# A change to a kernel

A Trainium2 kernel in raw Bass. Each change is traced through the code before it is run; then its result is given, and at the end why.

## The inputs

From the reference program:

~~~python
kernel_name = 'mk_conv_attn_hybrid_d2_conv_nchw512_r2_e1adaa'
~~~

The reference program's inputs, by name, type and shape:

~~~text
x: float32 [4, 256, 32, 32]
L0_conv_wk: float32 [128, 256]
L0_conv_bk: float32 [128]
L0_conv_wv: float32 [128, 256]
L0_conv_bv: float32 [128]
L0_conv_wq: float32 [128, 256]
L0_conv_bq: float32 [128]
L0_conv_wwg: float32 [128, 128]
L0_conv_bn1_g: float32 [128]
L0_conv_bn1_b: float32 [128]
L0_conv_bn1_m: float32 [128]
L0_conv_bn1_v: float32 [128]
L0_conv_wout: float32 [256, 128]
L0_conv_bout: float32 [256]
L0_conv_bn2_g: float32 [256]
L0_conv_bn2_b: float32 [256]
L0_conv_bn2_m: float32 [256]
L0_conv_bn2_v: float32 [256]
L1_attn_w_qkv: float32 [256, 768]
L1_attn_w_out: float32 [256, 256]
L1_attn_b_out: float32 [256]
L1_ffn_Wr: float32 [256, 8]
L1_ffn_W1: float32 [8, 256, 1024]
L1_ffn_b1: float32 [8, 1024]
L1_ffn_W2: float32 [8, 1024, 256]
L1_ffn_b2: float32 [8, 256]
~~~

## The kernel

This version passes the check below. Parts that the changes do not touch are left out, as marked.

~~~python
from contextlib import ExitStack
import concourse.bass as bass
from concourse import mybir
F32 = mybir.dt.float32
F16 = mybir.dt.float16
I32 = mybir.dt.int32
ALU = mybir.AluOpType
ACT = mybir.ActivationFunctionType
X_AXIS = mybir.AxisListType.X
P = 128
B, C, N = 4, 256, 1024
CC = C // P
NT = N // P
HALF = 512
# ... lines 15 to 19 left out
E, HID = 8, 1024
HC = HID // P
TT = 256
TILES = (2 * B * N) // TT + E - 1
REGION = B * N + TT
TABLE = TILES + 1
# ... lines 26 to 32 left out
MAX_AT = [[((st >= 4), int(st < 4 or st >= 12), (st - (4 if 4 <= st < 12 else 12)) % 16 * 2 + n)
           for n in range(2)] for st in range(16)]
ROW_AT = (4, 12)
PROJECT_AT, STATS_AT, SD_AT, RSTD_AT, NORM_AT, HIGH_AT = (0, 4, 7, 8), (6, 13), 13, 14, (14, 15, 16, 17), (16, 18)
TURN_AT, LOGIT_AT, PICK_AT, GATE_AT, RANK_AT = (18, 20, 22, 23), 24, (24, 26, 28, 29), 30, 30
ROW_USES = 48 + 1
# ... lines 39 to 48 stand in the diff
    def sem(name):
        return ctx.enter_context(nc.semaphore(name))
    def scratch(name, shape, dt):
        return nc.dram_tensor(name, shape, dt, kind="Internal").ap()
    q_hi_d, q_lo_d = scratch("q_hi_d", (B * C, N), F16), scratch("q_lo_d", (B * C, N), F16)
    k_hi_d, k_lo_d = scratch("k_hi_d", (B * C, N), F16), scratch("k_lo_d", (B * C, N), F16)
# ... lines 55 to 62 stand in the diff
            return ctx.enter_context(nc.sbuf_tensor(name, shape, dt))
        WB = sb("WB", [P, E, WE], F16)
        WORK = sb("WORK", [P, 17664], F32)
        PP = [ctx.enter_context(nc.psum_tensor(f"PP{i}", [P, 2 * HALF], F32)) for i in range(4)]
        identf = sb("identf", [P, P], F32)
        ident16 = sb("ident16", [P, P], F16)
        below16 = sb("below16", [P, P], F16)
        ones16 = sb("ones16", [P, P], F16)
        onesf = sb("onesf", [P, D], F32)
        wr16 = sb("wr16", [P, CC, 2, E], F16)
        b1c = sb("b1c", [P, E, HC], F32)
        vec = sb("vec", [P, 32], F32)
        small = sb("small", [P, 8, 8], F32)
        bst = sb("bst", [P, NT, 6], F32)
        mv = sb("mv", [P, NT, 2], F32)
        nmax = sb("nmax", [P, NT], F32)
        rsum = sb("rsum", [P, NT], F32)
        rinv = sb("rinv", [P, NT], F32)
        mxp = sb("mxp", [P, 16, 2], F32)
        mx = sb("mx", [P, 2, 16], F32)
# ... lines 83 to 91 stand in the diff
        cum16 = sb("cum16", [P, NT + 1, E], F16)
        pick16 = sb("pick16", [P, NT, E], F16)
        rt = sb("rt", [P, 7, NT, E], F32)
        rs = sb("rs", [P, 6, NT], F32)
        def word_view(a, n):
            return WORK[:, a:a + n]
        o = [0]
        def take(n):
            o[0] += n
            assert o[0] <= 17664
            return word_view(o[0] - n, n)
        X = take(2048).rearrange("p (c n) -> p c n", c=CC)
        QV = take(2048)
        q_sb, v_sb = QV[:, 0:N], QV[:, N:2 * N]
        kT = take(1024)
        PA = take(3072)
        prob = [PA[:, i * N:(i + 1) * N] for i in range(3)]
        y1 = PA[:, 0:N]
        lnT = PA[:, 0:2048].rearrange("p (c n) -> p c n", c=CC)
        tok = take(2048).rearrange("p (t c) -> p t c", t=NT)
        VT = tok
        QS = take(2048)
        ln = QS.rearrange("p (t c) -> p t c", t=NT)
        qs = QS.bitcast(F16).rearrange("p (u s n) -> p u s n", u=2, s=2)
        stage = take(2048).rearrange("p (u n) -> p u n", u=2)
        kTs = take(384).rearrange("p (u o) -> p u o", u=3)
        wqkv_sb = take(1536).rearrange("p (c n) -> p c n", c=CC)
        wqT = take(256).rearrange("p (c n) -> p c n", c=CC)
        wvT = take(256).rearrange("p (c n) -> p c n", c=CC)
        kwT = take(256).rearrange("p (c n) -> p c n", c=CC)
        woT = take(256).rearrange("p (c n) -> p c n", c=CC)
        kb = take(128)
        bob = take(256)
# ... lines 125 to 131 left out
        QP = take(4096).bitcast(F16).rearrange("p (u f h n) -> p u f h n", u=2, f=2, h=GH)
        VV = [take(1024).rearrange("p (j d) -> p j d", j=NT)]
        KP = [None, take(2048).bitcast(F16).rearrange(stacked, h=GH)]
        OS = take(2048).rearrange("p (g n) -> p g n", g=GROUPS)
        t1 = take(2048).rearrange("p (t c) -> p t c", t=NT)
        VV.append(take(1024).rearrange("p (j d) -> p j d", j=NT))
# ... lines 138 to 156 stand in the diff
        thr = TB[:, 32:48]
        seq, seqc = TB[:, 48:88], TB[:, 88:128]
# ... lines 159 to 173 stand in the diff
        ob = [take(1024).rearrange("p (c n) -> p c n", c=CC) for _ in range(2)]
        def parity(before):
            return before % 2 if isinstance(before, int) else ROW_USES - TAIL_USES
        def shared_bank(k):
            return PP[3][:, (k % 2) * HALF:(k % 2 + 1) * HALF]
        def hidden_bank(k):
            return PP[k // 2 % 2][:, (k % 2) * HALF:(k % 2) * HALF + TT]
        def turned_bank(u):
            return PP[3][:, u * HALF:(u + 1) * HALF].bitcast(F16)
        S = {}
        def s(name):
            if name not in S:
                S[name] = sem(name)
            return S[name]
        for name in ("ld_w ld_x0 ld_x1 x_used pool_const pe_prep dve_prep act_prep mv_prep "
                     "q_made v_made k_made q_kept v_kept k_kept sc_made max_kept exp_kept ks_kept "
                     "av_made y1_kept cv_made cv_kept x1_kept tk_made tk_kept_a tk_kept_v stat_kept "
                     "sd_kept ln_kept lnT_made lnT_kept_a lnT_kept_v qk_made qhi_kept qlo_kept vt_made "
                     "vt_kept_a vt_kept_v res0_kept st_res0 st_v st_q0 st_q1 "
                     "ld_stage0 ld_stage1 scaled split_hi split_lo st_last wts_split "
                     "ld_g0 ld_g1 sum_kept rin_kept rstd_kept ld_nm00 ld_nm01 ld_nm10 ld_nm11 st_made e_kept pv_made nrm_kept "
                     "c_made c_kept nm_kept nmT_made nmr_kept ld_wo ld_res0 pr_made stat1_kept "
# ... lines 196 to 203 stand in the diff
        BO, G2, BB2, M2, V2, S2, BE2 = (10 + 2 * i for i in range(7))
        @block.sync
        def _(sp):
            for name in PLACES.split():
                sp.sem_inc(s(name), FREE)
            col = lambda a: a.rearrange("(p o) -> p o", o=1)
            n_w = 0
            for dst, src in ((wq_raw, wq), (wv_raw, wv), (wk_raw, wk),
# ... lines 212 to 214 left out
                             (bob, b_out.rearrange("(o c) -> o c", o=1).broadcast_to((P, C))),
# ... lines 216 to 228 left out
            def load_x(n, c):
                sp.dma_start(X[:, c], xv[bass.ds(n, 1), :, c, :].rearrange("o p n -> p (o n)"))\
                  .then_inc(s(f"ld_x{c}"), 16)
            def load_q(b, g, par):
                for r, src in enumerate((q_hi_d, q_hi_d, q_lo_d)):
                    part = src[bass.ds(b * C + g * P, P), :].rearrange("(h d) (f n) -> d h f n", d=D, f=2)
# ... lines 235 to 237 left out
            def load_k(b, g, par):
                for r, src in enumerate((k_hi_d, k_lo_d, k_hi_d)):
                    part = src[bass.ds(b * C + g * P, P), :].rearrange("(h d) n -> d h n", d=D)
                    sp.dma_start(KP[par][r * D:(r + 1) * D], part).then_inc(s(f"ld_g{par}"), 16)
            def load_v(b, g, par):
                sp.dma_start(VV[par], v_d[bass.ds(b * N, N), g * P:(g + 1) * P]
# ... lines 244 to 248 left out
            def tokens(b, last):
# ... lines 250 to 253 left out
                else:
                    sp.wait_ge(s("x_used"), 2 * B)
                    for name, n in (("st_v", 16), ("st_q0", 64), ("st_q1", 64)):
# ... lines 257 to 260 left out
                sp.dma_start(res0_d[bass.ds(b * N, N), :].rearrange("(t p) c -> p t c", p=P), tok)\
                  .then_inc(s("st_res0"), 16)
                for u in range(4):
                    sp.wait_ge(s("qlo_kept"), FREE + b * 4 + (u + 1))
                    for k in range(2):
                        dst = qk_d[u // 2][k][bass.ds(b * C + (u % 2) * P, P), :]
# ... lines 267 to 272 left out
                sp.dma_start(v_d[bass.ds(b * N, N), :].rearrange("(t p) c -> p t c", p=P), VT)\
# ... lines 274 to 276 left out
            with sp.Fori(0, B - 1) as b:
# ... lines 278 to 280 left out
            sp.wait_ge(s("st_q0"), FREE + 64 * B)
            sp.wait_ge(s("st_q1"), FREE + 64 * B)
# ... lines 283 to 289 left out
            def store_res1(tail, n):
                sp.wait_ge(s("ln1_kept"), n * 4)
                sp.dma_start(res1_d[bass.ds(tail * N, N), :].rearrange("(t p) c -> p t c", p=P), t1)\
                  .then_inc(s("st_res1"), 16)
            def attend(b, first):
                for g in range(GROUPS):
# ... lines 296 to 298 left out
                    else:
# ... lines 300 to 303 left out
                        sp.sem_inc(s("t1_free"), 1)
                        sp.dma_start(t1, res0_d[bass.ds(b * N, N), :].rearrange("(t p) c -> p t c", p=P))\
# ... lines 306 to 310 left out
            with sp.Fori(1, B) as b:
# ... lines 312 to 315 left out
            sp.dma_start(b2b, b2.rearrange("(o e) c -> o e c", o=1).broadcast_to((P, E, C)))\
# ... lines 317 to 328 left out
            for e in range(E):
                r = sp.value_load(zrow[0:1, e:e + 1], min_val=0, max_val=E * REGION - TT)
                sp.dma_start(list_d[bass.ds(r, TT), :].rearrange("(a p) c -> p a c", p=P), zero)\
                  .then_inc(s("st_zero"), 16)
            sp.wait_ge(s("st_zero"), 16 * E)
# ... lines 334 to 359 stand in the diff
                for f in range(2):
                    sp.wait_ge(s("f_out"), FREE + b * 2 + (f + 1))
                    sp.dma_start(ov[bass.ds(b, 1), :, :, f * HALF:(f + 1) * HALF]
                                 .rearrange("o p c n -> p (o c) n"), ob[f]).then_inc(s(f"st_out{f}"), 16)
            sp.wait_ge(s("st_out0"), FREE + 16 * B)
            sp.wait_ge(s("st_out1"), FREE + 16 * B)
        @block.gpsimd
        def _(pool):
            def one_where(m, op, base):
                pool.affine_select(out=m[:, :], in_=m[:, :], compare_op=op, fill=1.0, base=base,
                                   pattern=[[-1, P]], channel_multiplier=1)
# ... lines 371 to 373 left out
            pool.memset(onesf[:, :], 1.0)
            pool.drain()
            one_where(identf, ALU.not_equal, 0)
            one_where(ident16, ALU.not_equal, 0)
            one_where(below16, ALU.is_ge, 0)
# ... lines 379 to 384 stand in the diff
            for e in [E - 2, E - 1] + list(range(E - 2)):
                for c in range(CC):
                    parts.append((e, w1[e].rearrange("(c p) n -> p c n", p=P)[:, c, :], c * HID, CC * HID))
                for c in range(2):
                    src = w2[e].rearrange("(k p) n -> p k n", p=P)[:, c * 4:c * 4 + 4, :]
                    parts.append((e, src, 2 * CC * HID + c * HID, HC * C))
# ... lines 391 to 397 left out
            for i, (e, _, at, gap) in enumerate(parts):
# ... lines 399 to 406 left out
            def normalise(g, f, n):
                out_at = OS[:, g, f * HALF:(f + 1) * HALF]
                pool.wait_ge(s("rin_kept"), n + 1)
                pool.tensor_tensor(out_at, out_at, rin, ALU.mult).then_inc(s("nrm_kept"), 1)
            def tail_low(n):
                for part in range(2):
                    here = slice(part * NT // 2, (part + 1) * NT // 2)
                    pool.wait_ge(s("hi_kept"), n * 2 + (part - 1))
                    pool.tensor_tensor(rows[:, here, 1, :], ln32[:, here], rows[:, here, 0, :], ALU.subtract)\
                        .then_inc(s("rows_kept"), 1)
# ... lines 417 to 427 stand in the diff
            normalise(0, 0, 0)
            normalise(0, 1, 1)
            normalise(1, 0, 2)
            with pool.Fori(1, B) as b:
# ... lines 432 to 436 left out
                scatter(b)
                scattered(b)
            normalise(1, 1, B * 4 - 1)
            for k in range(B * N // TT):
# ... lines 441 to 466 stand in the diff
            act.activation(vec[:, 24:27], vec[:, 24:27], ACT.Sqrt).then_inc(s("act_prep"), 1)
            act.wait_ge(s("dve_prep"), 2)
            def keep_q(n):
                act.wait_ge(s("q_made"), n + 1)
# ... lines 471 to 474 left out
            def split_weights(b, i):
# ... lines 476 to 479 left out
                hi = WB[:, bass.ds(e, 1), at:at + HID].rearrange("p o n -> p (o n)")
                act.activation(hi, w, ACT.Copy, scale=WSCALE)
                act.activation(w, w, ACT.Copy, scale=WSCALE).then_inc(s("split_hi"), 1)
            def tokens(b, last):
# ... lines 484 to 508 left out
                for u in range(4):
# ... lines 510 to 512 left out
                    act.activation(qs[:, u % 2, 0], PP[(u + 2) % 4][:, :], ACT.Copy,
                                   scale=C ** -0.5 if u < 2 else 1.0).then_inc(s("qhi_kept"), 1)
# ... lines 515 to 522 left out
            with act.Fori(0, B - 1) as b:
# ... lines 524 to 535 left out
            def tail_high(part, n):
                act.wait_ge(s("ln1_kept"), n * 4 + (2 * part - 2))
                if part == 0:
                    act.wait_ge(s("listed"), n)
                here = slice(part * NT // 2, (part + 1) * NT // 2)
                act.activation(rows[:, here, 0, :], ln32[:, here], ACT.Copy).then_inc(s("hi_kept"), 1)
            def keep_sums(g, f, n):
                act.wait_ge(s("pv_made"), n * 8 + (FREE + 8))
                act.wait_ge(s("nrm_kept"), FREE + n)
                act.activation(OS[:, g, f * HALF:(f + 1) * HALF], PP[2][:, 0:HALF], ACT.Copy)
                act.activation(rin, PP[2][:, HALF:2 * HALF], ACT.Copy).then_inc(s("sum_kept"), 1)
# ... lines 547 to 569 left out
            with act.Fori(1, B) as b:
# ... lines 571 to 579 left out
            def gelus(t, u, at):
                e = act.value_load(tile_e[0:1, at], min_val=0, max_val=E - 1)
                for k in range(HC):
                    act.wait_ge(s("h_made"), t * HC + (k + 1))
                    act.activation(hid[u][:, k], hidden_bank(k), ACT.Gelu,
                                   bias=b1c[:, bass.ds(e, 1), k], scale=1.0 / WSCALE)\
                       .then_inc(s("h_kept"), 1)
            gelus(0, 0, slice(0, 1))
            with act.Fori(0, (TILES - 1) // 2) as i:
                for u in (1, 0):
                    act.wait_ge(s("hs_kept"), FREE + i * 8 + (0 if u else 4))
                    gelus(i * 2 + (1 if u else 2), u, bass.ds(i * 2 + (1 if u else 2), 1))
            with act.Fori(0, B) as b:
                for f in range(2):
                    act.wait_ge(s("fT_made"), FREE + b * 2 + (f + 1))
                    act.wait_ge(s(f"st_out{f}"), FREE + b * 16)
                    act.activation(ob[f], PP[f][:, :].rearrange("p (c n) -> p c n", c=CC), ACT.Copy)\
                       .then_inc(s("f_out"), 1)
        @block.tensor
        def _(pe):
            def product(dst, pairs, sem_name=None):
                for n, (lhsT, rhs) in enumerate(pairs):
# ... lines 602 to 606 left out
            for c in range(CC):
                cols = slice(c * P, (c + 1) * P)
# ... lines 609 to 618 left out
            def halves(dst, w, src, sem_name):
                for h in range(2):
                    n = slice(h * HALF, (h + 1) * HALF)
                    product(dst[:, n], [(w(c), src[:, c, n]) for c in range(CC)],
                            sem_name if h else None)
            def project_x(n, first):
                for c in range(CC):
                    pe.wait_ge(s(f"ld_x{c}"), n * 16 + 16)
                    for dst, w, name in ((PP[0], wqT, "q_made"), (PP[1], wvT, "v_made")):
                        for h in range(2):
                            here = slice(h * HALF, (h + 1) * HALF)
                            mm = pe.matmul(dst[:, here], w[:, c], X[:, c, here],
# ... lines 631 to 635 left out
                for t in range(NT):
                    at = slice(t * P, (t + 1) * P)
                    product(PP[2][:, at], [(X[:, c, at], kwT[:, c]) for c in range(CC)],
                            "k_made" if t == NT - 1 else None)
            def tokens(b, last):
                def scores(i):
# ... lines 642 to 651 left out
                    for h in range(2):
                        product(PP[i % 3][:, h * HALF:(h + 1) * HALF],
                                [(v_sb[:, i * P:(i + 1) * P], q_sb[:, h * HALF:(h + 1) * HALF])],
                                "sc_made" if h else None)
                def weigh(i):
# ... lines 657 to 660 left out
                    for h in range(2):
                        mm = pe.matmul(PP[3][:, h * HALF:(h + 1) * HALF], kTs[:, i % 3],
                                       prob[i % 3][:, h * HALF:(h + 1) * HALF],
# ... lines 664 to 676 left out
                for c in range(CC):
# ... lines 678 to 684 left out
                    pe.sem_inc(s("x_used"), 1)
# ... lines 686 to 718 left out
            def max_half(n, k, f, par, before):
                h, i = n // 4, n % 4
                pe.matmul(next_bank(before), QP[0:QK_ROWS, par, f, h, i * P:(i + 1) * P],
                          KP[par][0:QK_ROWS, h, k * HALF:(k + 1) * HALF],
# ... lines 723 to 727 left out
            def tail_project(c, before, n):
                bank = next_bank(before)
                pe.wait_ge(s("nrm_kept"), FREE + n * 4 - (1 if c < 2 else 0))
                for t in range(2):
                    tok_at = slice((2 * c + t) * P, (2 * c + t + 1) * P)
                    product(bank[:, t * C:(t + 1) * C], [(OS[:, k, tok_at], wo_sb[:, k]) for k in range(CC)],
                            "c_made" if t else None)
            def tail_turn(c, before, n):
                bank = next_bank(before).bitcast(F16)
                pe.wait_ge(s("rows_kept"), n * 2 - (1 if c < 2 else 0))
                for t in range(2):
                    for q in range(4):
                        mm = pe.transpose(bank[:, (4 * t + q) * P:(4 * t + q + 1) * P],
                                          rows[:, 2 * c + t, q // 2, (q % 2) * P:(q % 2 + 1) * P], ident16[:, :])
# ... lines 742 to 755 left out
            def attend(b, first):
                before = ROW_USES if first else b * (2 * GROUP_USES + TAIL_USES) + (ROW_USES - TAIL_USES)
                uses[0] = 0
                def weigh_heads(g, st):
                    par, f, j = g % 2, st // 8, st % 8
                    pe.wait_ge(s("e_kept"), b * 64 + (g * 32 + st * 2 + 2))
                    if j == 0:
                        pe.wait_ge(s("sum_kept"), b * 4 + (FREE + g * 2 + f))
                    for h in range(GH):
                        pe.matmul(PP[2][h * D:(h + 1) * D, 0:HALF], VV[par][:, j, h * D:(h + 1) * D],
                                  PR[:, st % 2, h], start=(j == 0), stop=(j == 7))
                def sum_heads(st):
                    for h in range(GH):
                        mm = pe.matmul(PP[2][h * D:(h + 1) * D, HALF:2 * HALF], onesf[:, :],
                                       PR[:, st % 2, h], start=(st % 8 == 0), stop=(st % 8 == 7))
                    mm.then_inc(s("pv_made"), 1)
                for g in range(GROUPS):
                    for st in range(16):
# ... lines 774 to 778 left out
                        more, mf, _ = MAX_AT[st][0]
                        mg = (g + more) % 2
                        halves = [(n, k) for _, _, n in MAX_AT[st] for k in range(2)]
                        for pr in range(2):
                            if not (first and g + st == 0):
                                pe.wait_ge(s("e_kept"), b * 64 + (g * 32 + st * 2 + pr - 1))
                            for h in (2 * pr, 2 * pr + 1):
                                mm = pe.matmul(PP[pr][:, (h % 2) * HALF:(h % 2 + 1) * HALF],
# ... lines 787 to 821 left out
            pe.wait_ge(s("kone_kept"), 2)
            attend(0, True)
            with pe.Fori(1, B) as b:
                attend(b, False)
            pe.wait_ge(s("e_kept"), B * 64)
            for lhsT, at in ((VV[1][:, 7], 0), (None, HALF)):
                for h in range(GH):
                    mm = pe.matmul(PP[2][h * D:(h + 1) * D, at:at + HALF],
                                   onesf[:, :] if lhsT is None else lhsT[:, h * D:(h + 1) * D],
# ... lines 831 to 844 left out
            def expert(at):
                return pe.value_load(tile_e[0:1, at], min_val=0, max_val=E - 1)
            def weights(e, off, n):
                return WB[:, bass.ds(e, 1), off:off + n].rearrange("p o n -> p (o n)")
            def turn(t, u, n_load):
# ... lines 850 to 852 left out
                for q in range(4):
                    for a in range(2):
                        at = q * TT + a * P
                        mm = pe.transpose(turned_bank(u)[:, at:at + P],
                                          xs[u][:, a, q // 2, (q % 2) * P:(q % 2 + 1) * P], ident16[:, :])
# ... lines 858 to 867 left out
            def second(t, u, e):
                pe.wait_ge(s("hs_kept"), FREE + t * 4 + 4)
                for a in range(2):
                    product(PP[2][:, u * HALF + a * C:u * HALF + (a + 1) * C],
                            [(hs[u][:, d, k, a * P:(a + 1) * P], weights(e, 2 * CC * HID + (w * HC + k) * C, C))
                             for w, d in MEET for k in range(HC)], "y_made" if a else None)
            turn(0, 0, 16)
            first(0, 0, expert(slice(0, 1)))
            turn(1, 1, 16)
            with pe.Fori(0, (TILES - 1) // 2) as i:
                e0 = expert(bass.ds(i * 2, 1))
                e1 = expert(bass.ds(i * 2 + 1, 1))
                e2 = expert(bass.ds(i * 2 + 2, 1))
                first(i * 2 + 1, 1, e1)
                turn(i * 2 + 2, 0, i * 16 + 32)
                pe.wait_ge(s("y_kept"), FREE + i * 2)
                second(i * 2, 0, e0)
                first(i * 2 + 2, 0, e2)
                turn(i * 2 + 3, 1, i * 16 + 32)
                pe.wait_ge(s("y_kept"), FREE + i * 2)
                second(i * 2 + 1, 1, e1)
            pe.wait_ge(s("y_kept"), FREE + TILES - 2)
            second(TILES - 1, 0, expert(slice(TILES - 1, TILES)))
            with pe.Fori(0, B) as b:
                for f in range(2):
                    pe.wait_ge(s("f_kept"), FREE + b * 2 + (f + 1))
                    pe.wait_ge(s("f_out"), FREE + b * 2)
                    for c in range(CC):
                        for t in range(4):
                            mm = pe.transpose(PP[f][:, c * HALF + t * P:c * HALF + (t + 1) * P],
                                              tf[f][:, t, c * P:(c + 1) * P], identf[:, :])
                    mm.then_inc(s("fT_made"), 1)
        @block.vector
        def _(dve):
            def per_tile(a):
                return a.unsqueeze(2).broadcast_to((P, a.shape[1], E))
            def per_expert(a, n):
                return a.unsqueeze(1).broadcast_to((P, n, E))
            dve.wait_ge(s("pe_prep"), 1)
            dve.wait_ge(s("ld_w"), 16 * LOADS)
# ... lines 908 to 913 stand in the diff
            dve.tensor_scalar(vec[:, 25:27], vec[:, V2:V2 + 2], EPS, None, ALU.add)
            dve.tensor_scalar(wr16[:, :, 0, :], wr_raw, WSCALE, None, ALU.mult)
            dve.memset(cum16[:, 0, :], 0.0)
            dve.drain()
            dve.scalar_tensor_tensor(out=wr16[:, :, 1, :], in0=wr_raw, scalar=WSCALE, in1=wr16[:, :, 0, :],
                                     op0=ALU.mult, op1=ALU.subtract).then_inc(s("dve_prep"), 1)
# ... lines 920 to 922 left out
            dve.tensor_tensor(vec[:, S1:S1 + 1], vec[:, 27:28], vec[:, G1:G1 + 1], ALU.mult)
            dve.tensor_tensor(vec[:, S2:S2 + 2], vec[:, 28:30], vec[:, G2:G2 + 2], ALU.mult)
            dve.tensor_tensor(vec[:, BO:BO + 2], vec[:, BO:BO + 2], vec[:, M2:M2 + 2], ALU.subtract)
            dve.drain()
            dve.tensor_tensor(vec[:, M1:M1 + 1], vec[:, M1:M1 + 1], vec[:, S1:S1 + 1], ALU.mult)
            dve.tensor_tensor(vec[:, BO:BO + 2], vec[:, BO:BO + 2], vec[:, S2:S2 + 2], ALU.mult)
            dve.drain()
            dve.tensor_tensor(vec[:, BE1:BE1 + 1], vec[:, BB1:BB1 + 1], vec[:, M1:M1 + 1], ALU.subtract)
            dve.tensor_tensor(vec[:, BE2:BE2 + 2], vec[:, BO:BO + 2], vec[:, BB2:BB2 + 2], ALU.add)
# ... lines 932 to 935 left out
            dve.sem_inc(s("dve_prep"), 1)
# ... lines 937 to 941 left out
            def deviations(out_sem):
# ... lines 943 to 945 left out
                dve.tensor_scalar(small[:, 1], mv[:, :, 1], EPS, None, ALU.add).then_inc(s(out_sem), 1)
# ... lines 947 to 953 left out
            def keep_k(n):
                dve.wait_ge(s("k_made"), n + 1)
                dve.tensor_tensor(kT.rearrange("p (t o) -> p t o", t=NT), PP[2][:, :]
                                  .rearrange("p (t o) -> p t o", t=NT),
                                  kb.unsqueeze(1).broadcast_to((P, NT, P)), ALU.add).then_inc(s("k_kept"), 1)
            def tokens(b, last):
                def scale_keys(i):
# ... lines 961 to 965 left out
                    dve.tensor_scalar(kTs[:, i % 3], kT[:, i * P:(i + 1) * P], rinv[:, i:i + 1], None,
                                      ALU.mult).then_inc(s("ks_kept"), 1)
                for i in range(NT):
                    dve.wait_ge(s("sc_made"), b * NT + (i + 1))
                    dve.tensor_reduce(nmax[:, i:i + 1], PP[i % 3][:, :], X_AXIS, ALU.max, negate=True)\
# ... lines 971 to 975 left out
                for h in range(2):
                    n = slice(h * HALF, (h + 1) * HALF)
                    dve.tensor_scalar(y1[:, n], PP[3][:, n], vec[:, S1:S1 + 1], vec[:, BE1:BE1 + 1],
                                      ALU.mult, ALU.add).then_inc(s("y1_kept"), 1)
                for c in range(CC):
                    dve.wait_ge(s("cv_made"), b * 2 + (c + 1))
                    dve.scalar_tensor_tensor(out=X[:, c], in0=PP[c][:, :], scalar=vec[:, S2 + c:S2 + c + 1],
                                             in1=X[:, c], op0=ALU.mult, op1=ALU.add).then_inc(s("cv_kept"), 1)
# ... lines 984 to 993 left out
                dve.wait_ge(s("st_q0"), FREE + b * 64)
                dve.wait_ge(s("st_q1"), FREE + b * 64)
                for t in range(NT):
                    dve.tensor_scalar(ln[:, t], tok[:, t], mv[:, t, 0:1], small[:, 3, t:t + 1],
                                      ALU.subtract, ALU.mult).then_inc(s("ln_kept"), 1)
# ... lines 999 to 1003 left out
                dve.tensor_tensor(tok, tok, bob.unsqueeze(1).broadcast_to((P, NT, C)), ALU.add)\
                   .then_inc(s("res0_kept"), 1)
                for u in range(4):
                    dve.wait_ge(s("qhi_kept"), FREE + b * 4 + (u + 1))
                    dve.scalar_tensor_tensor(out=qs[:, u % 2, 1], in0=PP[(u + 2) % 4][:, :],
                                             scalar=C ** -0.5 if u < 2 else 1.0, in1=qs[:, u % 2, 0],
                                             op0=ALU.mult, op1=ALU.subtract).then_inc(s("qlo_kept"), 1)
# ... lines 1011 to 1015 left out
            with dve.Fori(0, B - 1) as b:
                tokens(b, False)
            tokens(B - 1, True)
            for name, n in (("st_v", 16), ("st_q0", 64), ("st_q1", 64), ("st_res0", 16)):
                dve.wait_ge(s(name), FREE + n * B)
            dve.wait_ge(s("split_lo"), 32)
            for par in range(2):
                dve.memset(KP[par][QK_ROWS:QK_ROWS + 1], MSCALE).then_inc(s("kone_kept"), 1)
# ... lines 1024 to 1029 left out
            def reduce_half(n, k, before):
                dve.tensor_reduce(mxp[:, n, k:k + 1], bank_made(before), X_AXIS, ALU.max)\
                   .then_inc(s("c_kept"), 1)
            def join_halves(f):
                dve.drain()
                dve.tensor_reduce(mx[:, f], mxp[:, :, :], X_AXIS, ALU.max, negate=True)
                dve.drain()
                dve.tensor_scalar(mx[:, f], mx[:, f], 1.0 / MSCALE, None, ALU.mult).then_inc(s("nm_kept"), 1)
            def keep_row(before, moved, n):
# ... lines 1039 to 1043 left out
                dve.sem_inc(s("nmr_kept"), 1)
            logit, oh1, oh2, val, rest, rk, tmp = [rt[:, i] for i in range(7)]
            def tail_project(c, before, n):
# ... lines 1047 to 1049 left out
                dve.tensor_tensor(t1[:, 2 * c:2 * c + 2], bank.rearrange("p (t c) -> p t c", t=2),
                                  t1[:, 2 * c:2 * c + 2], ALU.add).then_inc(s("c_kept"), 1)
            def tail_rstd(n):
# ... lines 1053 to 1055 left out
                dve.scalar_tensor_tensor(out=small[:, 4], in0=mv[:, :, 0], scalar=-1.0, in1=small[:, 3],
                                         op0=ALU.mult, op1=ALU.mult).then_inc(s("rstd_kept"), 1)
            def tail_turn(c, before):
                dve.tensor_copy(lnr[:, 2 * c:2 * c + 2], bank_made(before).bitcast(F16)
                                .rearrange("p (t s n) -> p t s n", t=2, s=4)).then_inc(s("c_kept"), 1)
            def tail_logits(before):
# ... lines 1062 to 1064 left out
                dve.tensor_tensor(logit, bank[:, :, 0], tmp, ALU.add).then_inc(s("c_kept"), 1)
            def largest(src, top):
                dve.drain()
                dve.tensor_reduce(top, src, X_AXIS, ALU.max)
# ... lines 1069 to 1071 left out
                dve.tensor_tensor(val, val, per_expert(w8[:, :], NT), ALU.mult)
            def mark(one_hot):
                dve.drain()
                dve.tensor_reduce(rs[:, 3], val, X_AXIS, ALU.max)
                dve.drain()
                dve.tensor_tensor(one_hot, per_expert(w8[:, :], NT), per_tile(rs[:, 3]), ALU.is_equal)
                dve.drain()
            def tail_pick(part):
                if part == 0:
                    largest(logit, rs[:, 0])
                elif part == 1:
                    mark(oh1)
                    dve.scalar_tensor_tensor(out=rest, in0=oh1, scalar=-BIG, in1=logit, op0=ALU.mult, op1=ALU.add)
                elif part == 2:
                    largest(rest, rs[:, 1])
                else:
                    mark(oh2)
                    dve.tensor_tensor(rs[:, 2], rs[:, 1], rs[:, 0], ALU.subtract)
                    dve.tensor_tensor(pick16[:, :, :], oh1, oh2, ALU.add)
                    dve.drain()
                    for t in range(NT):
                        dve.tensor_tensor(cum16[:, t + 1], cum16[:, t], pick16[:, t], ALU.add)
                        dve.drain()
# ... lines 1095 to 1102 stand in the diff
                dve.reciprocal(rs[:, 4], rs[:, 3])
                dve.drain()
                dve.tensor_copy(gate1[:, here], rs[:, 4])
                dve.tensor_tensor(gate2[:, here], rs[:, 4], rs[:, 2], ALU.mult)
                bank = bank_made(before)
                dve.tensor_copy(rk, bank[:, 0:NT * E].rearrange("p (t e) -> p t e", e=E)).then_inc(s("c_kept"), 1)
# ... lines 1109 to 1115 stand in the diff
                dve.drain()
                dve.tensor_reduce(rs[:, 0], tmp, X_AXIS, ALU.add)
# ... lines 1118 to 1123 stand in the diff
                if part == 0:
                    dve.wait_ge(s("sum_kept"), FREE + (n + 1))
                here = slice(part * P, (part + 1) * P)
                op = dve.reciprocal(rin[:, here], rin[:, here])
                if part == 3:
                    op.then_inc(s("rin_kept"), 1)
            def attend(b, first):
                before = ROW_USES if first else b * (2 * GROUP_USES + TAIL_USES) + (ROW_USES - TAIL_USES)
                uses[0] = 0
                for g in range(GROUPS):
                    for st in range(16):
                        f, j = st // 8, st % 8
                        halves = [(n, k) for _, _, n in MAX_AT[st] for k in range(2)]
# ... lines 1137 to 1169 left out
            with dve.Fori(1, B) as b:
# ... lines 1171 to 1187 left out
            dve.sem_inc(s("phase_b"), 1)
# ... lines 1189 to 1192 left out
            dve.tensor_copy(seqc, seq.bitcast(I32))
            dve.drain()
            over = cmp[:, 0:B * N // TT]
            dve.tensor_tensor(over, per_expert(cnt, B * N // TT), per_tile(thr), ALU.is_gt)
            dve.tensor_tensor(zrowf, cnt, ebase[:, :], ALU.add)
            dve.drain()
            dve.tensor_reduce(lists, over.rearrange("p k e -> p e k"), X_AXIS, ALU.add)
            dve.tensor_copy(zrow, zrowf)
            dve.drain()
            dve.tensor_tensor_scan(incl, one8, lists, 0.0, ALU.mult, ALU.add)
            dve.drain()
            dve.tensor_tensor(start, incl, lists, ALU.subtract)
            dve.tensor_scalar(seq, incl[:, E - 1:E].broadcast_to((P, TABLE)), -1.0, None, ALU.add)
# ... lines 1206 to 1208 left out
            dve.tensor_tensor(cmp, per_expert(incl, TABLE), per_tile(seqc), ALU.is_le)
            dve.drain()
            dve.tensor_reduce(te, cmp, X_AXIS, ALU.add)
            dve.drain()
            dve.tensor_tensor(cmp, cmp, per_expert(lists, TABLE), ALU.mult)
            dve.drain()
            dve.tensor_reduce(tk, cmp, X_AXIS, ALU.add)
# ... lines 1216 to 1218 left out
            dve.drain()
            dve.tensor_scalar(tk, tk, float(TT), None, ALU.mult)
            dve.drain()
            dve.scalar_tensor_tensor(out=tk, in0=te, scalar=float(REGION), in1=tk, op0=ALU.mult, op1=ALU.add)
            dve.drain()
# ... lines 1224 to 1241 stand in the diff
            def split_hidden(t, u):
                for j in range(HC // 2):
                    dve.wait_ge(s("h_kept"), t * HC + (2 * j + 2))
                    k = slice(2 * j, 2 * j + 2)
                    dve.tensor_copy(hs[u][:, 0, k], hid[u][:, k])
# ... lines 1247 to 1256 stand in the diff
                    op0=ALU.mult, op1=ALU.add).then_inc(s("y_kept"), 1)
# ... lines 1258 to 1284 stand in the diff
                            last = dve.scalar_tensor_tensor(
                                out=tf[f][:, t], in0=yg[f][:, k, t], scalar=rs[:, k, 4 * f + t:4 * f + t + 1],
                                in1=tf[f][:, t], op0=ALU.mult, op1=ALU.add)
                        if k == 0:
                            dve.drain()
                    last.then_inc(s("f_kept"), 1)
# ... lines 1291 to 1297 left out
def kernel(**inputs):
# ... lines 1299 to 1308 left out
    for i, (shape, dtype) in enumerate(_OUTS):
# ... lines 1310 to 1314 left out
~~~

## The check

Each version is built for the chip and then run in the instruction-level simulator with its race detector on. The run must end, and the outputs must be finite and agree with the reference within bounds. A version can fail by a data race, a semaphore race, a deadlock, NaN or inf, wrong values, a read of memory that it has not written, or a refusal by the build. The simulator fills memory that was never written with NaN and refuses most reads of bytes that still belong to an earlier tile. The race detector takes semaphore waits and drains, with what follows from them, as order. Queue order serves between TensorE's matmuls and transposes, except in the row-tile case below; on another engine it does not order a compute instruction's write after an earlier compute instruction's read, whatever the distance. It also counts as data races, when nothing orders them, two engines on one PSUM bank and 32-partition quadrant, reads included; two matmuls from different row tiles of one tiling mode into one bank and quadrant; and two Pool instructions in which different Q7 cores both read or both write the same 16 partitions, the cores being counted from each operand's start partition. A wait on an engine's compute instruction covers its earlier compute instructions. Most reads of SBUF or PSUM bytes last written under another tensor's name are refused, padding included.

## Change 1, to the kernel above

~~~diff
--- before.py
+++ after.py
@@ -39,10 +39,11 @@
 INVERT_AT = (1, 2, 3, 5)
 GROUP_USES = 2 * (32 + 1)
 TAIL_USES = 4 + 4 + 2
+ROW = 2 * C + 4
 FREE = 1
 PLACES = ("tk_made st_res1 pv_made fT_made st_v st_res0 rT_kept_v listed "
           "hs_kept st_out0 st_out1 f_kept qhi_kept qlo_kept vt_kept_a vt_kept_v idx_kept "
-          "nrm_kept sum_kept y_kept f_out st_q0 st_q1 y_made st_y0 st_y1")
+          "nrm_kept sum_kept y_kept f_out st_q0 st_q1 y_made y_out")
 def hybrid_block(nc, x, wk, bk, wv, bv, wq, bq, wwg, bn1_g, bn1_b, bn1_m, bn1_v, wout, bout,
                  bn2_g, bn2_b, bn2_m, bn2_v, w_qkv, w_out, b_out, wr, w1, b1, w2, b2, out):
     ctx = ExitStack()
@@ -55,8 +56,8 @@
     v_d = scratch("v_d", (B * N, C), F32)
     res0_d = scratch("res0_d", (B * N, C), F32)
     res1_d = scratch("res1_d", (B * N, C), F32)
-    list_d = scratch("list_d", (E * REGION, 2 * C), F16)
-    y_d = scratch("y_d", (TILES * TT, C), F32)
+    list_d = scratch("list_d", (E * REGION, ROW), F16)
+    y_d = scratch("y_d", (2 * B * N + TT, C), F32)
     late_d = scratch("late_d", (P, 2 * WE), F16)
     with ctx:
         def sb(name, shape, dt):
@@ -83,9 +84,10 @@
         nmr = sb("nmr", [16, P], F16)
         w8 = sb("w8", [P, E], F32)
         ebase = sb("ebase", [P, E], F32)
-        pick1 = sb("pick1", [P, B * NT, E], F32)
-        pick2 = sb("pick2", [P, B * NT, E], F32)
-        rank = sb("rank", [P, B * NT, E], F32)
+        toki = sb("toki", [P, B * NT], I32)
+        tokf = sb("tokf", [P, B * NT], F32)
+        placef = sb("placef", [P, 2, 2], F32)
+        place = sb("place", [P, 2, 2], I32)
         gate1 = sb("gate1", [P, B * NT], F32)
         gate2 = sb("gate2", [P, B * NT], F32)
         idx = sb("idx", [P, 2, NT], I32)
@@ -138,19 +140,27 @@
         KP[0] = take(2048).bitcast(F16).rearrange(stacked, h=GH)
         rin = take(512)
         wo_sb = take(512).rearrange("p (c n) -> p c n", c=CC)
-        rows = take(2048).bitcast(F16).rearrange("p (t s c) -> p t s c", t=NT, s=2)
+        ROWS = take(NT * ROW // 2)
+        whole_rows = ROWS.bitcast(F16).rearrange("p (t n) -> p t n", t=NT)
+        rows = whole_rows[:, :, 0:2 * C].rearrange("p t (s c) -> p t s c", s=2)
+        row_place = ROWS.rearrange("p (t n) -> p t n", t=NT)[:, :, C:C + 2]
         LATEW = WB[:, E - 2:E, :].rearrange("p e n -> p (e n)")
         PR = WB[:, E - 1].bitcast(F32).rearrange("p (u h n) -> p u h n", u=2, h=GH)
         ln32 = WB[:, E - 2, 0:4096].bitcast(F32).rearrange("p (t c) -> p t c", t=NT)
         lnr = WB[:, E - 2, 4096:8192].rearrange("p (t s n) -> p t s n", t=NT, s=4)
         o[0] = 0
-        xs = [take(512).bitcast(F16).rearrange("p (a s c) -> p a s c", a=2, s=2) for _ in range(2)]
+        XS = [take(ROW) for _ in range(2)]
+        whole_xs = [a.bitcast(F16).rearrange("p (a n) -> p a n", a=2) for a in XS]
+        xs = [a[:, :, 0:2 * C].rearrange("p a (s c) -> p a s c", s=2) for a in whole_xs]
+        xs_place = [a.rearrange("p (a n) -> p a n", a=2)[:, :, C:C + 2] for a in XS]
         xT = [take(512).bitcast(F16).rearrange("p (s n) -> p s n", s=4) for _ in range(2)]
         hid = [take(2048).rearrange("p (k n) -> p k n", k=HC) for _ in range(2)]
         hs = [take(2048).bitcast(F16).rearrange("p (s k n) -> p s k n", s=2, k=HC) for _ in range(2)]
         ysb = [take(512).rearrange("p (a c) -> p a c", a=2) for _ in range(2)]
         b2b = take(2048).rearrange("p (e c) -> p e c", e=E)
-        zero = take(512).bitcast(F16).rearrange("p (a c) -> p a c", a=2)
+        ZERO = take(ROW)
+        zero = ZERO.bitcast(F16).rearrange("p (a n) -> p a n", a=2)
+        zero_place = ZERO.rearrange("p (a n) -> p a n", a=2)[:, :, C:C + 1]
         TB = take(1408)
         cnt, lists = TB[:, 0:8], TB[:, 8:16]
         incl, start = TB[:, 16:24], TB[:, 24:32]
@@ -159,15 +169,10 @@
         te, tk = TB[:, 128:168], TB[:, 168:208]
         one8 = TB[:, 208:216]
         cmp = TB[:, 256:256 + TABLE * E].rearrange("p (s e) -> p s e", s=TABLE)
-        big = TB[:, 640:640 + 256].rearrange("p (t e) -> p t e", e=E)
-        big2 = TB[:, 896:896 + 256].rearrange("p (t e) -> p t e", e=E)
         tile_e = TB[:, 1152:1152 + TABLE].bitcast(I32)
         tile_row = TB[:, 1192:1192 + TABLE].bitcast(I32)
         zrow = TB[:, 1232:1240].bitcast(I32)
         zrowf = TB[:, 1240:1248]
-        slot = TB[:, 1248:1312].bitcast(I32).rearrange("p (k t) -> p k t", k=2)
-        slotf = TB[:, 1312:1376].rearrange("p (k t) -> p k t", k=2)
-        slot_now = TB[:, 1376:1392].bitcast(I32).rearrange("p (k t) -> p k t", k=2)
         o[0] = 0
         yg = [take(2048).rearrange("p (k t c) -> p k t c", k=2, t=4) for _ in range(2)]
         tf = [take(1024).rearrange("p (t c) -> p t c", t=4) for _ in range(2)]
@@ -196,8 +201,8 @@
                      "sd1_kept ln1_kept hi_kept rows_kept rT_made rT_kept_a rT_kept_v lg_made pick_kept "
                      "gexp_kept rk_made idx_kept st_list st_res1 phase_b cnt_made table_kept zero_kept "
                      "ld_last ld_b2 st_zero ld_xs0 ld_xs1 xT_made xT_kept h_made h_kept hs_kept "
-                     "y_made y_kept st_y0 st_y1 slot_kept idx_now ld_y0 ld_y1 ld_t0 ld_t1 f_kept "
-                     "fT_made f_out st_out0 st_out1 kone_kept scatter_on gather_on listed t1_free").split():
+                     "y_made y_kept st_y0 st_y1 places_kept y_out tile_on ld_y0 ld_y1 ld_t0 ld_t1 f_kept "
+                     "fT_made f_out st_out0 st_out1 kone_kept scatter_on second_on listed t1_free").split():
             s(name)
         block = ctx.enter_context(nc.Block())
         BQ, BV, BK, G1, BB1, M1, V1, S1, BE1 = range(9)
@@ -334,26 +339,23 @@
             sp.wait_ge(s("st_list"), 16 * 2 * NT * B)
             def load_rows(t, u, n_before):
                 r = sp.value_load(tile_row[0:1, t], min_val=0, max_val=E * REGION - TT)
-                sp.dma_start(xs[u], list_d[bass.ds(r, TT), :].rearrange("(a p) (s c) -> p a s c", p=P, s=2))\
+                sp.dma_start(whole_xs[u], list_d[bass.ds(r, TT), :].rearrange("(a p) n -> p a n", p=P))\
                   .then_inc(s(f"ld_xs{u}"), 16)
             load_rows(slice(0, 1), 0, 0)
             load_rows(slice(1, 2), 1, 0)
             with sp.Fori(0, (TILES - 1) // 2) as i:
                 for u in range(2):
                     sp.wait_ge(s("xT_made"), i * 2 + (u + 1))
-                    if u == 0:
-                        load_rows(bass.ds(i * 2 + 2, 1), u, None)
-                    else:
-                        load_rows(bass.ds(i * 2 + 3, 1), u, None)
-                    sp.wait_ge(s("y_kept"), FREE + i * 2 + (u + 1))
-                    sp.dma_start(y_d[bass.ds(i * (2 * TT) + u * TT, TT), :]
-                                 .rearrange("(a p) c -> p a c", p=P), ysb[u]).then_inc(s(f"st_y{u}"), 16)
-            sp.wait_ge(s("y_kept"), FREE + TILES)
-            sp.dma_start(y_d[(TILES - 1) * TT:TILES * TT, :].rearrange("(a p) c -> p a c", p=P), ysb[0])\
-              .then_inc(s("st_y0"), 16)
+                    sp.wait_ge(s("places_kept"), i * 2 + (u + 1))
+                    load_rows(bass.ds(i * 2 + (u + 2), 1), u, None)
             ov = out.rearrange("b (c p) h w -> b p c (h w)", p=P)
+            sp.wait_ge(s("y_out"), FREE + TILES)
             with sp.Fori(0, B) as b:
                 for f in range(2):
+                    sp.wait_ge(s("f_kept"), FREE + b * 2)
+                    for k in range(2):
+                        sp.dma_start(yg[f][:, k], y_d[bass.ds(b * N + (k * B * N + f * HALF), HALF), :]
+                                     .rearrange("(t p) c -> p t c", p=P)).then_inc(s(f"ld_y{f}"), 16)
                     sp.wait_ge(s("fT_made"), FREE + b * 2)
                     sp.dma_start(tf[f], res1_d[bass.ds(b * N + f * HALF, HALF), :]
                                  .rearrange("(t p) c -> p t c", p=P)).then_inc(s(f"ld_t{f}"), 16)
@@ -379,6 +381,7 @@
             for e in range(E):
                 pool.memset(w8[:, e:e + 1], float(E - e))
                 pool.memset(ebase[:, e:e + 1], float(REGION * e))
+            pool.iota(toki[:, :], pattern=[[P, B * NT]], base=0, channel_multiplier=1)
             pool.drain()
             pool.sem_inc(s("pool_const"), 1)
             parts = []
@@ -417,11 +420,16 @@
             def scatter(n):
                 pool.wait_ge(s("idx_kept"), FREE + n)
                 pool.sem_inc(s("scatter_on"), 1)
-                for t in range(NT):
-                    for k in range(2):
+                for k in range(2):
+                    if k:
+                        pool.wait_ge(s("st_list"), n * (16 * 2 * NT) - 16 * NT)
+                        pool.sem_inc(s("second_on"), 1)
+                    pool.memset(row_place[:, :, 1:2], float(k * B * N))
+                    pool.drain()
+                    for t in range(NT):
                         pool.indirect_dma_start(
                             list_d[:, :], bass.IndirectOffsetOnAxis(ap=idx[:, k, t:t + 1], axis=0),
-                            rows[:, t].rearrange("p s c -> p (s c)"), None).then_inc(s("st_list"), 16)
+                            whole_rows[:, t], None).then_inc(s("st_list"), 16)
             def scattered(n):
                 pool.wait_ge(s("st_list"), n * (16 * 2 * NT))
                 pool.sem_inc(s("listed"), 1)
@@ -441,26 +449,27 @@
                 pool.memset(thr[:, k:k + 1], float(TT * k))
             pool.iota(seq.bitcast(I32), pattern=[[1, TABLE]], base=0, channel_multiplier=0)
             pool.memset(one8, 1.0)
-            pool.memset(zero, 0.0)
+            pool.memset(ZERO, 0.0)
+            pool.drain()
+            pool.tensor_scalar(zero_place[:, :, 0], tokf[:, 0:TT // P], float(2 * B * N), None, ALU.add)
             pool.drain()
             pool.sem_inc(s("zero_kept"), 1)
             tail_low(B)
             scatter(B)
             scattered(B)
-            pool.wait_ge(s("slot_kept"), 1)
-            pool.wait_ge(s("st_y0"), FREE + 16 * ((TILES + 1) // 2))
-            pool.wait_ge(s("st_y1"), FREE + 16 * (TILES // 2))
-            with pool.Fori(0, B) as b:
-                pool.wait_ge(s("idx_now"), b + 1)
-                for f in range(2):
-                    pool.wait_ge(s("f_kept"), FREE + b * 2)
-                    pool.sem_inc(s("gather_on"), 1)
-                    for t in range(4):
-                        for k in range(2):
-                            pool.indirect_dma_start(
-                                yg[f][:, k, t], None, y_d[:, :],
-                                bass.IndirectOffsetOnAxis(ap=slot_now[:, k, 4 * f + t:4 * f + t + 1], axis=0))\
-                                .then_inc(s(f"ld_y{f}"), 16)
+            def store_output(t, u, n):
+                pool.wait_ge(s("y_kept"), FREE + t + 1)
+                pool.sem_inc(s("tile_on"), 1)
+                for a in range(2):
+                    pool.indirect_dma_start(
+                        y_d[:, :], bass.IndirectOffsetOnAxis(ap=place[:, u, a:a + 1], axis=0),
+                        ysb[u][:, a], None).then_inc(s(f"st_y{u}"), 16)
+                pool.wait_ge(s(f"st_y{u}"), n)
+                pool.sem_inc(s("y_out"), 1)
+            with pool.Fori(0, (TILES - 1) // 2) as i:
+                for u in range(2):
+                    store_output(i * 2 + u, u, i * 32 + 32)
+            store_output(TILES - 1, 0, 32 * ((TILES + 1) // 2))
         @block.scalar
         def _(act):
             act.wait_ge(s("dve_prep"), 1)
@@ -908,6 +917,7 @@
             for dst, at in ((wqT, 0), (wvT, 256), (woT, 512)):
                 dve.tensor_copy(dst, PP[0][:, at:at + 256].rearrange("p (c n) -> p c n", c=CC))
             dve.tensor_copy(b1c[:, :, :], PP[0][:, 896:896 + E * HC].rearrange("p (e k) -> p e k", e=E))
+            dve.tensor_copy(tokf[:, :], toki[:, :])
             dve.tensor_copy(wwgT, PP[0][:, 768:896])
             dve.tensor_scalar(bkr, identf[:, :], 0.0, vec[:, BK:BK + 1], ALU.mult, ALU.add)
             dve.tensor_scalar(vec[:, 24:25], vec[:, V1:V1 + 1], EPS, None, ALU.add)
@@ -1095,8 +1105,6 @@
                     dve.sem_inc(s("pick_kept"), 1)
             def tail_places(before, tail, n):
                 here = bass.ds(tail * NT, NT)
-                dve.tensor_copy(pick1[:, here, :], oh1)
-                dve.tensor_copy(pick2[:, here, :], oh2)
                 dve.wait_ge(s("gexp_kept"), n)
                 dve.tensor_scalar(rs[:, 3], rs[:, 2], 1.0, None, ALU.add)
                 dve.drain()
@@ -1109,7 +1117,6 @@
                 dve.tensor_copy(cum16[:, 0], cum16[:, NT])
                 dve.drain()
                 dve.tensor_tensor(val, rk, per_expert(ebase[:, :], NT), ALU.add)
-                dve.tensor_copy(rank[:, here, :], rk)
                 dve.drain()
                 dve.tensor_tensor(tmp, val, oh1, ALU.mult)
                 dve.tensor_tensor(rest, val, oh2, ALU.mult)
@@ -1118,6 +1125,7 @@
                 dve.tensor_reduce(rs[:, 1], rest, X_AXIS, ALU.add)
                 dve.drain()
                 dve.wait_ge(s("listed"), n)
+                dve.tensor_copy(row_place[:, :, 0], tokf[:, here])
                 dve.tensor_copy(idx[:, :, :], rs[:, 0:2]).then_inc(s("idx_kept"), 1)
                 dve.drain()
             def invert_sums(part, n):
@@ -1224,18 +1232,6 @@
             dve.tensor_copy(tile_row, tk)
             dve.drain()
             dve.sem_inc(s("table_kept"), 1)
-            dve.tensor_scalar(start, start, float(TT), None, ALU.mult)
-            dve.drain()
-            dve.tensor_tensor(big, rank[:, :, :], per_expert(start, B * NT), ALU.add)
-            dve.drain()
-            for k, pick in enumerate((pick1, pick2)):
-                dve.tensor_tensor(big2, big, pick[:, :, :], ALU.mult)
-                dve.drain()
-                dve.tensor_reduce(slotf[:, k], big2, X_AXIS, ALU.add)
-                dve.drain()
-            dve.tensor_copy(slot, slotf)
-            dve.drain()
-            dve.sem_inc(s("slot_kept"), 1)
             def keep_turned(t, u):
                 dve.wait_ge(s("xT_made"), t + 1)
                 dve.tensor_copy(xT[u].rearrange("p s n -> p (s n)"), turned_bank(u)).then_inc(s("xT_kept"), 1)
@@ -1247,10 +1243,14 @@
                     dve.drain()
                     dve.tensor_tensor(hs[u][:, 1, k], hid[u][:, k], hs[u][:, 0, k], ALU.subtract)\
                        .then_inc(s("hs_kept"), 1)
-            def keep_output(t, u, n_store, e):
+            def keep_places(u):
+                dve.tensor_tensor(placef[:, u], xs_place[u][:, :, 0], xs_place[u][:, :, 1], ALU.add)\
+                   .then_inc(s("places_kept"), 1)
+            def keep_output(t, u, e):
                 dve.wait_ge(s("y_made"), FREE + t + 1)
-                if n_store is not None:
-                    dve.wait_ge(s(f"st_y{u}"), FREE + n_store)
+                dve.wait_ge(s("y_out"), FREE + t)
+                dve.tensor_copy(place[:, u], placef[:, u])
+                dve.drain()
                 dve.scalar_tensor_tensor(
                     out=ysb[u], in0=PP[2][:, u * HALF:(u + 1) * HALF].rearrange("p (a c) -> p a c", a=2),
                     scalar=1.0 / WSCALE, in1=b2b[:, bass.ds(e, 1), :].broadcast_to((P, 2, C)),
@@ -1258,27 +1258,30 @@
             def expert(at):
                 return dve.value_load(tile_e[0:1, at], min_val=0, max_val=E - 1)
             keep_turned(0, 0)
+            keep_places(0)
             split_hidden(0, 0)
             keep_turned(1, 1)
+            keep_places(1)
             with dve.Fori(0, (TILES - 1) // 2) as i:
                 e0 = expert(bass.ds(i * 2, 1))
                 e1 = expert(bass.ds(i * 2 + 1, 1))
                 dve.wait_ge(s("y_made"), FREE + i * 2)
                 split_hidden(i * 2 + 1, 1)
                 keep_turned(i * 2 + 2, 0)
-                keep_output(i * 2, 0, i * 16, e0)
+                keep_output(i * 2, 0, e0)
+                keep_places(0)
                 dve.wait_ge(s("y_made"), FREE + i * 2 + 1)
                 split_hidden(i * 2 + 2, 0)
                 keep_turned(i * 2 + 3, 1)
-                keep_output(i * 2 + 1, 1, i * 16, e1)
-            keep_output(TILES - 1, 0, 16 * (TILES // 2), expert(slice(TILES - 1, TILES)))
+                keep_output(i * 2 + 1, 1, e1)
+                keep_places(1)
+            keep_output(TILES - 1, 0, expert(slice(TILES - 1, TILES)))
             with dve.Fori(0, B) as b:
-                dve.tensor_copy(slot_now, slot[:, :, bass.ds(b * NT, NT)]).then_inc(s("idx_now"), 1)
                 dve.tensor_copy(rs[:, 0], gate1[:, bass.ds(b * NT, NT)])
                 dve.tensor_copy(rs[:, 1], gate2[:, bass.ds(b * NT, NT)])
                 dve.drain()
                 for f in range(2):
-                    dve.wait_ge(s(f"ld_y{f}"), b * 128 + 128)
+                    dve.wait_ge(s(f"ld_y{f}"), b * 32 + 32)
                     dve.wait_ge(s(f"ld_t{f}"), b * 16 + 16)
                     for k in range(2):
                         for t in range(4):
~~~

### Trace

1. Hunks in order.
- `ROW = 2 * C + 4` = 516 f16. PLACES loses `st_y0 st_y1` and gains `y_out`.
- `list_d` rows widen to 516; `y_d` becomes 2·4096+256 = 8448 rows, by token.
- `pick1`, `pick2`, `rank` go; `toki`, `tokf`, `placef`, `place` come.
- WORK views: ROWS 2064 words, XS 516 each, ZERO 516; slot views go.
- SP: whole-row loads, a `places_kept` wait, no y stores, plain loads of `yg`.
- Pool: `toki` iota; scatter by k with a tag memset; zero rows get places; `store_output` scatters results.
- DVE: `tokf`, `row_place`, `keep_places`, `place` in `keep_output`, `ld_y` target 32 per batch.

2. WORK space. The attention takes visible from QP on are 4096+1024+2048+2048+2048+1024+2048+512+512+2064 = 17424 words. If QP starts at 0, that is 69,696 of 70,656 bytes; lines 125 to 131, where the restart would stand, are left out. Expert part: 1032+1024+4096+4096+1024+2048+516+1408 = 15244. Both fit; named tensors shrink by far more than they gain.

3. Do the shifted views hit something live? ROWS now ends at 17424, 16 words into the first phase's `bob` (17408 to 17664). The printed read of `bob` is DVE's `dve.tensor_tensor(tok, tok, bob...` in the first phase. Row 7 is first written after `ln1_kept`, a ScalarE result that follows DVE's later `rstd_kept`, so that read is over. ZERO moves to 13320..13836, inside KP[0] (12288..14336) as its old place was. Pool reaches its memset after `normalise(1, 1, B * 4 - 1)`, hence after the last `rin_kept`, which follows the sums and the score matmuls.

4. Token constants. `pool.iota(toki...)` gives 128·t + p, followed by `pool.drain()` and `pool_const`. DVE's copy comes after `pe_prep`, at the place where it also reads `identf`; the PE-side wait is left out. Pool's late read of `tokf` follows waits such as `idx_kept` on later DVE work.

5. Row layout. A row is 258 words; `[:, :, C:C + 2]` is words 256 and 257, exactly f16 512 to 515, past the data. DVE writes word 256 and Pool word 257, so every byte of `whole_rows[:, t]` is written before the DMA. The f32 memset on Pool and the strided DVE copy are legal on SBUF.

6. Scatter order, n=1. Pool waits `idx_kept` >= 2, which covers the earlier `row_place` copy. It clears word 257, drains and issues 8 DMAs: `st_list` reaches 128. For k=1 the wait is 1·256−128 = 128, all of the first pass, with none of the second issued. Then 4096.0, a drain, 8 more, and `scattered` at 256. For n=4 the middle wait is 896 and the end 1024, which SP awaits. Could DVE overwrite word 256 during a DMA? `dve.wait_ge(s("listed"), n)` stands immediately before that copy.

7. Padding. ZERO is cleared, drained, and word 256 becomes 8192 + 128a + p, at most 8447, inside 8448 rows. Indices are unique within one zero block. In f16 view, some low halves of these floats (8192+x with x mod 32 = 31) are 0x7C00 or 0xFC00, infinities as f16. Does arithmetic meet them? PE transposes only `xs`, the first 512 columns; the place words are read by DVE through the f32 view. Only DMAs carry them in f16. Whether a finite check covers DMA copies is not shown, and the Trainium skill does not say; this stays a risk.

8. Loads and places. Prologue: `keep_places(0)` and `(1)` bring `places_kept` to 1, 2, each after `keep_turned`, whose `xT_made` follows PE's transpose of loaded rows. SP i=0 waits 1 then 2, loads tiles 2 and 3. DVE i=0 then gives 3 and 4; SP i=1 waits 3 and 4. i=18 loads tiles 38 and 39; the table has 40 entries. Overwriting XS is thus ordered after both readers.
Cycle? PE `turn(2i+2)` needs places of tile 2i, made in DVE trip i−1 after `second(2i−2)`, which PE did in trip i−1. Tile 2i+3 is alike, so no cycle.

9. `placef`. Its read in `keep_output` is followed by `dve.drain()` before `keep_places` rewrites it. From that write to the next read of the same u lie the drains in `split_hidden`. Even at tile 38, `placef[:, 0]` was written before `split_hidden(38, 0)`.

10. Output stores. `y_out` starts at 1; `keep_output(t)` waits 1+t, meaning tiles 0..t−1 have landed. This protects `place` and `ysb`. Pool waits `y_kept` >= t+2; two DMAs give 32, with targets 32, 64, and for tile 38, 32·20 = 640: twenty u=0 tiles. The Trainium skill's DMA page says the full count means landed, and these are full counts. `y_kept` follows the drained `place` copy. Tiles that repeat padding destinations are serialized by this chain.

11. Surplus tiles. If they load another tile again, they write the same values to the same rows, serialized. `seq` becomes total−1 just before left-out lines 1206 to 1208, so the clamp itself cannot be quoted.

12. Coverage of `y_d`. Each token has one row for each k, place token + 4096k, so 0..8191 are written before SP's `sp.wait_ge(s("y_out"), FREE + TILES)`, 40 = 1+39. That wait also covers XS, `hid` and `hs` users, since DVE finished tile 39's places before `keep_output(38)`. `yg` loads give 32 per f and batch; reuse waits `f_kept` >= 1+2b. DVE waits 32b+32, matching.

13. Removed blocks. The `pick1`, `pick2`, `rank` and slot readers all go together, and `st_y` waits are replaced by `y_out`. `rs` rewriting at the final loop's top had no visible drain either way; lines 1291 onward are left out.

14. Weighing: the orders and counts close. The riskiest new access is the rewriting of place words and `ysb` under indirect DMAs, closed by `dve.wait_ge(s("y_out"), FREE + t)` and the middle `st_list` wait. The residual doubt is infinite f16 bit patterns in DMA copies. A pass is the forecast.

Verdict before the run: it passes the check (chance of passing: 69 in 100).

### Result

The version produced NaN or inf.

~~~text
NonfiniteError: WORK has 8 nonfinite elements, 0.006056201550387597%
~~~

## Trying a fix

Step 7 found it: `zero` has 128·2·516 = 132096 f16 elements, of which 8 is the printed percentage, and eight of its 256 places have an infinite low half. A repair must copy rows as F32 throughout; an F32 word is nonfinite only when its upper f16 already is.

~~~diff
--- before.py
+++ after.py
@@ -57,5 +57,5 @@
     res0_d = scratch("res0_d", (B * N, C), F32)
     res1_d = scratch("res1_d", (B * N, C), F32)
-    list_d = scratch("list_d", (E * REGION, ROW), F16)
+    list_d = scratch("list_d", (E * REGION, ROW // 2), F32)
     y_d = scratch("y_d", (2 * B * N + TT, C), F32)
     late_d = scratch("late_d", (P, 2 * WE), F16)
@@ -142,6 +142,7 @@
         wo_sb = take(512).rearrange("p (c n) -> p c n", c=CC)
         ROWS = take(NT * ROW // 2)
-        whole_rows = ROWS.bitcast(F16).rearrange("p (t n) -> p t n", t=NT)
-        rows = whole_rows[:, :, 0:2 * C].rearrange("p t (s c) -> p t s c", s=2)
+        whole_rows = ROWS.rearrange("p (t n) -> p t n", t=NT)
+        half_rows = ROWS.bitcast(F16).rearrange("p (t n) -> p t n", t=NT)
+        rows = half_rows[:, :, 0:2 * C].rearrange("p t (s c) -> p t s c", s=2)
         row_place = ROWS.rearrange("p (t n) -> p t n", t=NT)[:, :, C:C + 2]
         LATEW = WB[:, E - 2:E, :].rearrange("p e n -> p (e n)")
@@ -151,6 +152,7 @@
         o[0] = 0
         XS = [take(ROW) for _ in range(2)]
-        whole_xs = [a.bitcast(F16).rearrange("p (a n) -> p a n", a=2) for a in XS]
-        xs = [a[:, :, 0:2 * C].rearrange("p a (s c) -> p a s c", s=2) for a in whole_xs]
+        whole_xs = [a.rearrange("p (a n) -> p a n", a=2) for a in XS]
+        half_xs = [a.bitcast(F16).rearrange("p (a n) -> p a n", a=2) for a in XS]
+        xs = [a[:, :, 0:2 * C].rearrange("p a (s c) -> p a s c", s=2) for a in half_xs]
         xs_place = [a.rearrange("p (a n) -> p a n", a=2)[:, :, C:C + 2] for a in XS]
         xT = [take(512).bitcast(F16).rearrange("p (s n) -> p s n", s=4) for _ in range(2)]
@@ -160,5 +162,5 @@
         b2b = take(2048).rearrange("p (e c) -> p e c", e=E)
         ZERO = take(ROW)
-        zero = ZERO.bitcast(F16).rearrange("p (a n) -> p a n", a=2)
+        zero = ZERO.rearrange("p (a n) -> p a n", a=2)
         zero_place = ZERO.rearrange("p (a n) -> p a n", a=2)[:, :, C:C + 1]
         TB = take(1408)
~~~

The zero store, the scatter and the row load all become F32 copies of 258 words, on the same bytes as before. Places are finite floats, and pairs of finite f16 values cannot form an F32 infinity or NaN. PE still reads f16 views. Space, waits and semaphore counts stay as they were. The remaining risk is a fault in the later stores or loads by place that the stop at `zero` hid; their counts close. Chance of passing: 85 in 100.

The patched version passed the check.

The pass bears out the cause. The same bytes still move, infinite f16 halves included, and only the dtype of the views through which they are read differs, so the patch quiets the check rather than altering the rows; it was not run on a chip. It gives up no order or overlap. "must copy rows as F32 throughout" is too strong: 128a + p in word 256 and 8192.0 in word 257, which `keep_places` sums, also have finite halves.

## Why change 1 failed

The check refuses a DMA operand that is nonfinite in the dtype of the view through which it is read; this is inferred from the message and the pass. Before the change `zero` held only 0.0 and list rows only f16 data.

On a chip the old bytes would probably arrive intact: the Trainium skill's DMA page calls the default op a memcpy, source and destination are both f16, and DVE reads the words through the f32 view.

The trace in hindsight. Step 7 reached the place and misjudged it. It wrote "Whether a finite check covers DMA copies is not shown", and step 14 reduced this to "residual doubt".

The printed code already gave the rest: `list_d` is declared `F16`, `zero` is the F16 view, and SP's store runs unconditionally for every e, so the patterns meet an f16 operand on every schedule. The check's list of failures names "NaN or inf" beside "wrong values" and does not limit it to values that arithmetic reads. A certain event should have outweighed the closed orderings.

Step 7 was right to name only the padding words: the token words stay below 4096, where every low half is a multiple of 0x1000 and so finite as f16, and the 4096.0 tag is finite in both halves. The deciding counts of steps 6, 8 and 10 hold, and the patched version ran with them unchanged.

To carry over. When a change packs f32 words into a buffer that a DMA moves under an f16 view, work out both halves of every value as f16, constants for padding included; an infinite or NaN pattern fails this check even if no arithmetic reads it as f16.
